# A change to a kernel

A Trainium2 kernel in raw Bass. Each change is traced through the code before it is run; then its result is given, and at the end why.

## The inputs

The reference program's inputs, by name, type and shape:

~~~text
x: float32 [8, 256, 256]
ctx_512: float32 [8, 64, 64]
L0_xattn_Wq: float32 [2048, 256]
L0_xattn_w_kc_q: float32 [16, 128, 192]
L0_xattn_w_kc_kv: float32 [16, 128, 64]
L0_xattn_W_qr: float32 [16, 192, 64]
L0_xattn_W_kr: float32 [16, 64, 64]
L0_xattn_Wo: float32 [256, 2048]
L0_ffn_w_gate_up: float32 [2048, 256]
L0_ffn_w_proj: float32 [256, 1024]
L1_xattn_Wq: float32 [2048, 256]
L1_xattn_w_kc_q: float32 [16, 128, 192]
L1_xattn_w_kc_kv: float32 [16, 128, 64]
L1_xattn_W_qr: float32 [16, 192, 64]
L1_xattn_W_kr: float32 [16, 64, 64]
L1_xattn_Wo: float32 [256, 2048]
L1_ffn_gate_w: float32 [8, 256]
L1_ffn_w1: float32 [8, 256, 176]
L1_ffn_w3: float32 [8, 256, 176]
L1_ffn_w2: float32 [8, 176, 256]
L1_ffn_sw1: float32 [256, 352]
L1_ffn_sw3: float32 [256, 352]
L1_ffn_sw2: float32 [352, 256]
L2_xattn_Wq: float32 [256, 256]
L2_xattn_Wkv_expand: float32 [512, 64]
L2_xattn_Wout: float32 [256, 256]
L2_ffn_Wg: float32 [704, 256]
L2_ffn_Wu: float32 [704, 256]
L2_ffn_Wd: float32 [256, 704]
L2_ffn_Wr: float32 [8, 256]
L2_ffn_Ag: float32 [8, 16, 256]
L2_ffn_Bg: float32 [8, 704, 16]
L2_ffn_Au: float32 [8, 16, 256]
L2_ffn_Bu: float32 [8, 704, 16]
L2_ffn_Ad: float32 [8, 16, 704]
L2_ffn_Bd: float32 [8, 256, 16]
L3_xattn_Wq: float32 [256, 256]
L3_xattn_Wkv_expand: float32 [512, 64]
L3_xattn_Wout: float32 [256, 256]
L3_ffn_gate_w: float32 [256, 8]
L3_ffn_gate_b: float32 [8]
L3_ffn_w1: float32 [8, 256, 1024]
L3_ffn_b1: float32 [8, 1024]
L3_ffn_w2: float32 [8, 1024, 256]
L3_ffn_b2: float32 [8, 256]
~~~

## The kernel

This version passes the check below. Parts that the changes do not touch are left out, as marked.

~~~python
from contextlib import ExitStack
import concourse.bass as bass
from concourse import mybir
F32 = mybir.dt.float32
BF16 = mybir.dt.bfloat16
ALU = mybir.AluOpType
ACT = mybir.ActivationFunctionType
AX = mybir.AxisListType
LAYERS = 8
P = 128
NB = 8
SQ = 256
D = 256
KC = D // P
# ... lines 15 to 24 left out
E = 8
# ... lines 26 to 33 left out
def ds(i, n):
    return bass.ds(i, n)
# ... lines 36 to 44 left out
def norm_tables(c, name):
# ... lines 46 to 50 left out
    with nc.Block() as block:
# ... lines 52 to 76 left out
        def _(act):
            act.wait_ge(n_var, 1)
            nc.scalar.activation(c.tmp0[:], c.tmp1[:], ACT.Sqrt).then_inc(n_std, 1)
class Attention:
    def __init__(self, c, ctx, name, fills, scale, causal):
# ... lines 82 to 84 left out
        sb = lambda n, s, d=F32: ctx.enter_context(nc.sbuf_tensor(f"{name}_{n}", s, d))
        self.sb = sb
        sem = lambda n: c.sem(f"{name}_{n}")
# ... lines 88 to 114 left out
    def head_dve(self, dve, b, p):
# ... lines 116 to 118 left out
        for t in range(2):
            nc.vector.tensor_scalar(self.xn[:, p, t, :], c.X[:, ds(2 * b + t, 1), :].rearrange("p a d -> p (a d)"),
                                    c.mean[:, ds(2 * b + t, 1)], c.rstd[:, ds(2 * b + t, 1)],
# ... lines 122 to 195 left out
    def tail_dve(self, dve, b, p):
        nc, c = self.nc, self.c
        dve.wait_ge(self.out_ready, b + 1)
        x = c.X[:, ds(2 * b, 2), :]
# ... lines 200 to 202 left out
        for t in range(2):
            ins = nc.vector.bn_stats(c.stats[:, ds(2 * b + t, 1), :].rearrange("p a s -> p (a s)"),
                                     c.X[:, ds(2 * b + t, 1), :].rearrange("p a d -> p (a d)"))
        ins.then_inc(self.added, 1)
    def run(self):
        nc = self.nc
        with nc.Block() as block:
            @block.tensor
            def _(pe):
                self.c.wait_loads(pe)
                credit(pe, self.scored, 1)
                credit(pe, self.p_filled, 1)
                def first(b, p):
                    self.head_pe(pe, b, p)
                    self.scores_pe(pe, b, p)
                def step(b, p):
                    self.head_pe(pe, b + 1, 1 - p)
                    self.scores_pe(pe, b + 1, 1 - p)
                    self.tail_pe(pe, b, p)
                pairs_of_steps(pe, first, step, lambda b, p: self.tail_pe(pe, b, p))
# ... lines 223 to 252 left out
class LatentAttention(Attention):
    def copy_context(self, dve, b, p):
        return self.nc.vector.tensor_copy(self.kv[:, p, :], self.c.BD[:, ds(b, 1), :].rearrange("p a l -> p (a l)"))
# ... lines 256 to 274 left out
class Attention0(LatentAttention):
# ... lines 276 to 310 left out
    def fold(self, raw_dram):
        nc, c = self.nc, self.c
        with ExitStack() as ctx:
            raw = ctx.enter_context(nc.sbuf_tensor("a0_raw", [P, 2, 2176], F32))
            Z = ctx.enter_context(nc.sbuf_tensor("a0_Z", [HALF, 4 * C], F32))
            Y = ctx.enter_context(nc.sbuf_tensor("a0_Y", [P, 2 * C], F32))
# ... lines 317 to 321 left out
            with nc.Block() as block:
                @block.sync
                def _(sp):
                    for p in range(2):
                        sp.dma_start(raw[:, p, :], raw_dram[p]).then_inc(loaded[p], 16)
                    with sp.Fori(1, NPAIR // 2) as i:
                        for p in range(2):
                            sp.wait_ge(f_ready, 2 * i + p - 1)
                            sp.dma_start(raw[:, p, :], raw_dram[ds(2 * i + p, 1)].rearrange("a p n -> p (a n)")
                                         ).then_inc(loaded[p], 16)
# ... lines 332 to 366 left out
                def _(act):
                    credit(act, f_copied, 1)
                    with act.Fori(0, NPAIR) as n:
                        act.wait_ge(z_ready, n + 1)
                        nc.scalar.activation(Z[:], PZ[0:HALF, 0:4 * C], ACT.Copy).then_inc(z_copied, 1)
                        act.wait_ge(y_ready, n + 1)
                        nc.scalar.activation(Y[:], PY[:, 0:2 * C], ACT.Copy).then_inc(y_copied, 1)
                        act.wait_ge(f_ready, n + 1)
                        nc.scalar.activation(self.NP[:, ds(n, 1), :].rearrange("p a d -> p (a d)"), PF,
                                             ACT.Copy).then_inc(f_copied, 1)
class Attention1(LatentAttention):
# ... lines 378 to 393 left out
        nc, n_ch = self.nc, self.NCH
        pe.wait_ge(self.evacuated, 9 * b + 1)
        for ch in range(n_ch):
# ... lines 397 to 432 left out
        for ch in range(self.NCH):
# ... lines 434 to 443 left out
    def fold(self, d):
        nc, c = self.nc, self.c
        with ExitStack() as ctx:
            raw = ctx.enter_context(nc.sbuf_tensor("a1_raw", [P, 2, 1536], F32))
            qkr = ctx.enter_context(nc.sbuf_tensor("a1_qkr", [C, 2 * H * HALF + H * C], F32))
            mask = ctx.enter_context(nc.sbuf_tensor("a1_mask", [P, 2, 2, P], F32))
# ... lines 450 to 453 left out
            with nc.Block() as block:
                @block.sync
                def _(sp):
                    for p in range(2):
                        sp.dma_start(raw[:, p, :], d["a1_raw"][p]).then_inc(loaded[p], 16)
                    sp.dma_start(qkr[:], d["a1_qkr"]).then_inc(q_loaded, 16)
                    sp.dma_start(mask[:].rearrange("p a c n -> p (a c n)"), d["a1_mask"]).then_inc(q_loaded, 16)
                    with sp.Fori(1, NPAIR // 2) as i:
                        for p in range(2):
                            sp.wait_ge(f_ready, 2 * i + p - 1)
                            sp.dma_start(raw[:, p, :], d["a1_raw"][ds(2 * i + p, 1)].rearrange("a p n -> p (a n)")
                                         ).then_inc(loaded[p], 16)
                    sp.dma_start(self.trig[:].rearrange("p a c n -> p (a c n)"), d["a1_trig"]).then_inc(t_loaded, 16)
                    sp.wait_ge(t_loaded, 16)
# ... lines 468 to 499 left out
                def _(dve):
                    dve.wait_ge(q_loaded, 32)
                    for j in range(NPAIR):
                        dve.wait_ge(g_ready, j + 1)
                        nc.vector.tensor_tensor(
                            self.G[:, j], self.SC[:, j % 2, 0:512].rearrange("p (c a n) -> p c a n", c=2, a=2),
                            mask[:, j % 2, :, None, :].to_broadcast([P, 2, 2, P]), ALU.mult).then_inc(g_masked, 1)
                @block.scalar
                def _(act):
                    credit(act, f_copied, 1)
                    with act.Fori(0, NPAIR) as n:
                        act.wait_ge(f_ready, n + 1)
                        for k in range(KC):
                            src = self.STG[:, k, 0:2 * CQ].rearrange("p (h a q) -> p h a q", h=2, a=2)
                            for ab in range(2):
                                nc.scalar.activation(
                                    self.M[:, k, ab, ds(n * CQ, CQ)].rearrange("p (h q) -> p h q", h=2),
                                    src[:, :, ab, :], ACT.Copy).then_inc(f_copied, 1)
                        nc.scalar.activation(self.NP[:, ds(n, 1), D:2 * D].rearrange("p a d -> p (a d)"),
                                             self.TR[:, 0, 0:D], ACT.Copy).then_inc(f_copied, 1)
class HeadAttention(Attention):
    def __init__(self, c, ctx, name):
        super().__init__(c, ctx, name, fills=2, scale=0.25, causal=True)
        self.W = self.sb("weights", [P, 1536])
# ... lines 524 to 531 left out
        self.w_loaded = c.sem(f"{name}_w_loaded")
    def load(self, w, mask):
        with self.nc.Block() as block:
            @block.sync
            def _(sp):
                sp.dma_start(self.W[:], w).then_inc(self.w_loaded, 16)
                sp.dma_start(self.mask[:], mask).then_inc(self.w_loaded, 16)
                sp.wait_ge(self.w_loaded, 32)
    def copy_context(self, dve, b, p):
        return self.nc.vector.tensor_copy(self.kv[0:C, p, :].rearrange("p (a l) -> p a l", a=2),
                                          self.c.ctxT[0:C, ds(b, 1), :].to_broadcast([C, 2, L]))
    def scores_pe(self, pe, b, p):
        nc = self.nc
        wq = self.W[:, 0:512].rearrange("p (k n) -> p k n", k=2)
        wk, wv = self.W[0:C, 512:768], self.W[0:C, 768:1024]
# ... lines 547 to 579 left out
    def values_pe(self, pe, b, p):
        nc = self.nc
        wo = self.W[:, 1024:1536].rearrange("p (g n) -> p g n", g=2)
# ... lines 583 to 597 left out
def transpose_x(c, name, XT, rows=None):
# ... lines 599 to 601 left out
    with ExitStack() as ctx:
        xn = ctx.enter_context(nc.sbuf_tensor(f"{name}_xn", [P, 2, 2, D], F32))
        PX = ctx.enter_context(nc.psum_tensor(f"{name}_px", [P, 2, 512], F32))
        with nc.Block() as block:
            @block.vector
            def _(dve):
                with dve.Fori(0, NB // 2) as i:
                    for p in range(2):
                        b = 2 * i + p
                        dve.wait_ge(filled, 2 + b - 1)
                        if rows is not None:
                            dve.wait_ge(stored[p], 16 * i + 16)
                        for t in range(2):
                            nc.vector.tensor_scalar(
                                xn[:, p, t, :], c.X[:, ds(2 * b + t, 1), :].rearrange("p a d -> p (a d)"),
                                c.mean[:, ds(2 * b + t, 1)], c.rstd[:, ds(2 * b + t, 1)],
                                ALU.subtract, ALU.mult).then_inc(normed, 1)
            if rows is not None:
                @block.sync
                def _(sp):
                    for p in range(2):
                        credit(sp, stored[p], 16)
                    with sp.Fori(0, NB // 2) as i:
                        for p in range(2):
                            b = 2 * i + p
                            sp.wait_ge(normed, 2 * b + 2)
                            sp.dma_start(rows[ds(b * SQ, SQ), :].rearrange("(t p) d -> p t d", p=P), xn[:, p]
                                         ).then_inc(stored[p], 16)
                    for p in range(2):
                        sp.wait_ge(stored[p], 16 * (NB // 2) + 16)
            @block.tensor
            def _(pe):
                credit(pe, filled, 2)
                with pe.Fori(0, NB // 2) as i:
                    for p in range(2):
                        b = 2 * i + p
                        pe.wait_ge(normed, 2 * b + 2)
                        pe.wait_ge(copied, 2 + b - 1)
                        for k in range(KC):
                            for t in range(2):
                                ins = nc.tensor.transpose(PX[:, p, (2 * k + t) * P:(2 * k + t + 1) * P],
                                                          xn[:, p, t, k * P:(k + 1) * P], c.ident[:])
                        ins.then_inc(filled, 1)
            @block.scalar
            def _(act):
                credit(act, copied, 2)
                with act.Fori(0, NB // 2) as i:
                    for p in range(2):
                        b = 2 * i + p
                        act.wait_ge(filled, 2 + b + 1)
                        nc.scalar.activation(XT[:, :, ds(b * SQ, SQ)], PX[:, p, :].rearrange("p (k s) -> p k s", k=KC),
                                             ACT.Copy).then_inc(copied, 1)
def gated(c, ctx, name, XT, W1, W3, W2, n_ch, comb=None, rms=False):
    nc = c.nc
    sb = lambda n, s: ctx.enter_context(nc.sbuf_tensor(f"{name}_{n}", s, F32))
# ... lines 657 to 673 left out
    with nc.Block() as block:
        @block.tensor
        def _(pe):
            def up(b, ch):
                n = n_ch * b + ch
                p = ch % 2
                x = lambda k: XT[:, k, ds(b * TB, TB)]
# ... lines 681 to 683 left out
                for k in range(KC):
                    ins = nc.tensor.matmul(PG[:, p, :], W1[:, k, cols], x(k), start=(k == 0), stop=(k == KC - 1))
# ... lines 686 to 690 left out
                if comb:
                    ins = nc.tensor.matmul(PC[:, p, :], sel[:, cols], combT[:, ds(b * TB, TB)], start=True, stop=True)
                ins.then_inc(up_ready, 1)
            def down(b, ch):
# ... lines 695 to 699 left out
                for t in range(TPB):
                    ins = nc.tensor.matmul(PY[:, t, :], HS[:, p, t * P:(t + 1) * P], W2[:, ch, :],
# ... lines 702 to 734 left out
        def _(dve):
# ... lines 736 to 739 left out
            with dve.Fori(0, NBLK) as b:
# ... lines 741 to 757 left out
                for t in range(TPB):
                    x = c.X[:, ds(TPB * b + t, 1), :].rearrange("p a d -> p (a d)")
# ... lines 760 to 765 left out
                for t in range(TPB):
                    nc.vector.bn_stats(c.stats[:, ds(TPB * b + t, 1), :].rearrange("p a s -> p (a s)"),
                                       c.X[:, ds(TPB * b + t, 1), :].rearrange("p a d -> p (a d)"))
# ... lines 769 to 771 left out
            def _(pool):
                with pool.Fori(0, NBLK) as b:
                    for ch in range(n_ch):
                        n, p = n_ch * b + ch, ch % 2
                        pool.wait_ge(h_done, n + 1)
                        if ch >= 2:
                            pool.wait_ge(down_done, n - 1)
                        nc.gpsimd.tensor_tensor(SQH[:, p, :], HS[:, p, :], HS[:, p, :], ALU.mult).then_inc(sq_done, 1)
def ternary_ffn(c, d):
# ... lines 781 to 783 left out
    with ExitStack() as ctx:
        XT = ctx.enter_context(nc.sbuf_tensor("f0_xT", [P, KC, NB * SQ], F32))
        WGU = ctx.enter_context(nc.sbuf_tensor("f0_wgu", [P, KC, 2 * F], F32))
        WP = ctx.enter_context(nc.sbuf_tensor("f0_wp", [P, F // P, D], F32))
        loaded, chain = c.sem("f0_loaded"), c.sem("f0_quant_chain")
        filled, copied = c.sem("f0_w_filled"), c.sem("f0_w_copied")
        with ExitStack() as q:
            raw = q.enter_context(nc.sbuf_tensor("f0_raw", [P, NG, 64], F32))
            w = q.enter_context(nc.sbuf_tensor("f0_w", [P, NG, 64], BF16))
            r = q.enter_context(nc.sbuf_tensor("f0_ratio", [P, NG, 64], BF16))
            m = q.enter_context(nc.sbuf_tensor("f0_below", [P, NG, 64], BF16))
            g = q.enter_context(nc.sbuf_tensor("f0_sum", [P, NG], F32))
            gn = q.enter_context(nc.sbuf_tensor("f0_threshold", [P, NG], F32))
            s = q.enter_context(nc.sbuf_tensor("f0_scale", [P, NG], BF16))
            idb = q.enter_context(nc.sbuf_tensor("f0_ident", [P, P], BF16))
            PW = q.enter_context(nc.psum_tensor("f0_pw", [P, 2, 1024], BF16))
            with nc.Block() as block:
                @block.sync
                def _(sp):
                    sp.dma_start(raw[:].rearrange("p g n -> p (g n)"), d["f0_w"]).then_inc(loaded, 16)
# ... lines 804 to 841 left out
                def _(act):
                    for f in range(6):
                        act.wait_ge(filled, f + 1)
                        if f < 4:
                            nc.scalar.activation(WGU[:, :, 512 * f:512 * (f + 1)],
                                                 PW[:, f % 2, :].rearrange("p (k n) -> p k n", k=KC), ACT.Copy
                                                 ).then_inc(copied, 1)
                        else:
                            nc.scalar.activation(WP[:, 4 * (f - 4):4 * (f - 3), :],
                                                 PW[:, f % 2, :].rearrange("p (j n) -> p j n", j=4), ACT.Copy
                                                 ).then_inc(copied, 1)
        transpose_x(c, "f0", XT)
        gated(c, ctx, "f0", XT, WGU[:, :, 0:F], WGU[:, :, F:2 * F], WP, F // P, rms=True)
def route(c, ctx, name, XT, gate, renorm, bias=None, transposed=False, by_slot=False,
          into=None):
    nc = c.nc
    sb = lambda n, s: ctx.enter_context(nc.sbuf_tensor(f"{name}_{n}", s, F32))
# ... lines 859 to 870 left out
    with ExitStack() as pctx:
        PL = pctx.enter_context(nc.psum_tensor(f"{name}_plogits", [P, NT, E], F32))
        PT = pctx.enter_context(nc.psum_tensor(f"{name}_pcomb", [P, 2, 512], F32))
        with nc.Block() as block:
# ... lines 875 to 891 left out
            def _(act):
                act.wait_ge(shifted, 1)
                nc.scalar.activation(Pr[:], Pr[:], ACT.Exp).then_inc(exped, 1)
                if transposed:
                    for f in range(NT // 4):
                        act.wait_ge(ct_filled, f + 1)
                        nc.scalar.activation(combT[:, 512 * f:512 * (f + 1)], PT[0:width, f % 2, :], ACT.Copy
                                             ).then_inc(ct_copied, 1)
# ... lines 900 to 952 left out
def moe_gated_ffn(c, d):
    nc = c.nc
    n_ch = 14
    with ExitStack() as ctx:
        sb = lambda n, s: ctx.enter_context(nc.sbuf_tensor(f"f1_{n}", s, F32))
        XT = sb("xT", [P, KC, NB * SQ])
        W1, W3, W2 = sb("w1", [P, KC, n_ch * P]), sb("w3", [P, KC, n_ch * P]), sb("w2", [P, n_ch, D])
        gate, sel = sb("router", [P, KC, E]), sb("sel", [E + 1, n_ch * P])
        loaded = c.sem("f1_loaded")
        with nc.Block() as block:
            @block.sync
            def _(sp):
                sp.dma_start(gate[:], d["f1_gate"]).then_inc(loaded, 16)
                sp.dma_start(sel[:], d["f1_sel"]).then_inc(loaded, 16)
                sp.dma_start(W1[:], d["f1_w1"]).then_inc(loaded, 16)
                sp.dma_start(W3[:], d["f1_w3"]).then_inc(loaded, 16)
                sp.dma_start(W2[:], d["f1_w2"]).then_inc(loaded, 16)
                sp.wait_ge(loaded, 80)
        transpose_x(c, "f1", XT)
        comb, combT = route(c, ctx, "f1", XT, gate, renorm=True, transposed=True)
        gated(c, ctx, "f1", XT, W1, W3, W2, n_ch, comb=(sel, combT))
def lora_ffn(c, d):
    nc = c.nc
    n_ch, R, SLOTS = 6, 16, 2
    F = n_ch * P
    with ExitStack() as ctx:
        sb = lambda n, s: ctx.enter_context(nc.sbuf_tensor(f"f2_{n}", s, F32))
# ... lines 980 to 988 left out
        with nc.Block() as block:
            @block.sync
            def _(sp):
                for t, n in ((gate, "gate"), (BB, "b"), (spread, "spread"), (AA, "a"), (WG, "wg"), (WU, "wu"),
                             (WD, "wd"), (AD, "ad"), (BD2, "bd")):
                    sp.dma_start(t[:], d[f"f2_{n}"]).then_inc(loaded, 16)
                sp.wait_ge(loaded, 144)
        transpose_x(c, "f2", XT)
        _, combT = route(c, ctx, "f2", XT, gate, renorm=False, transposed=True, by_slot=True)
# ... lines 998 to 1007 left out
        sem = lambda n: c.sem(f"f2_{n}")
# ... lines 1009 to 1016 left out
        with nc.Block() as block:
# ... lines 1018 to 1036 left out
            def _(act):
                for b in range(NBLK):
                    for i, src in ((0, PG), (1, PU)):
                        act.wait_ge(low_ready, 2 * b + i + 1)
                        if b:
                            act.wait_ge(low_masked, 4 * b)
                        nc.scalar.activation(LOW[:, i, :], src[:, 0, :], ACT.Copy, scale=2.0).then_inc(low_copied, 1)
                    for i in range(SLOTS):
                        act.wait_ge(w_ready, 2 * b + i + 1)
                        nc.scalar.activation(WM[:, i, b * TB:(b + 1) * TB], PA[:, i, :], ACT.Copy, scale=2.0
                                             ).then_inc(w_copied, 1)
            @block.vector
            def _(dve):
                for b in range(NBLK):
                    for i in range(2):
                        dve.wait_ge(low_copied, 2 * b + i + 1)
                        for slot, mask in ((0, PG), (1, PU)):
                            dve.wait_ge(low_ready, 2 * b + slot + 1)
                            nc.vector.tensor_tensor(TM[:, slot, i, b * TB:(b + 1) * TB], LOW[:, i, :], mask[:, 1, :],
                                                    ALU.mult).then_inc(low_masked, 1)
        def bank(ch, slot=None):
            return (3 * ch + (0 if slot is None else 1 + slot)) % 2
        with nc.Block() as block:
            @block.tensor
            def _(pe):
                def base(b, ch):
# ... lines 1063 to 1065 left out
                    for w, out in ((WG, PG), (WU, PU)):
                        for k in range(KC):
                            ins = nc.tensor.matmul(out[:, s, :], w[:, k, ch * P:(ch + 1) * P],
                                                   XT[:, k, ds(b * TB, TB)], start=(k == 0), stop=(k == KC - 1))
# ... lines 1070 to 1077 left out
                def expert(b, ch, e):
# ... lines 1079 to 1085 left out
                    for i, out in ((0, PG), (1, PU)):
                        ins = nc.tensor.matmul(out[:, s, :], BB[:, i, ch * P:(ch + 1) * P],
                                               TM[:, e, i, ds(b * TB, TB)], start=True, stop=True)
# ... lines 1089 to 1130 left out
            def _(dve):
                credit(dve, added, 1)
                with dve.Fori(0, NBLK) as b:
# ... lines 1134 to 1150 left out
                    for e in range(SLOTS):
                        dve.wait_ge(ea_done, NE * b + NE - 1 + e)
                        nc.vector.tensor_tensor(TA[:, e, :], PA[:, e, :], WM[:, e, ds(b * TB, TB)], ALU.mult
# ... lines 1154 to 1157 left out
                    for t in range(TPB):
                        x = c.X[:, ds(TPB * b + t, 1), :].rearrange("p a d -> p (a d)")
                        nc.vector.tensor_tensor(x, PY[:, t, :], x, ALU.add).then_inc(added, 1)
                    dve.wait_ge(added, 1 + TPB * b + TPB)
                    for t in range(TPB):
                        nc.vector.bn_stats(c.stats[:, ds(TPB * b + t, 1), :].rearrange("p a s -> p (a s)"),
                                           c.X[:, ds(TPB * b + t, 1), :].rearrange("p a d -> p (a d)"))
# ... lines 1165 to 1182 left out
def dispatch(c, ctx, name, comb):
    nc = c.nc
    NC2 = CHOICES * NT
    keep = lambda n, s, t: ctx.enter_context(nc.sbuf_tensor(f"{name}_{n}", s, t))
    token_at, place_of = keep("token_at", [P, NG], U32), keep("place_of", [P, NC2], U32)
    expert_of, weight = keep("expert_of", [P, NG], I32), keep("weight", [P, NC2], F32)
    with ExitStack() as tmp:
        sb = lambda n, s: tmp.enter_context(nc.sbuf_tensor(f"{name}_{n}", s, F32))
# ... lines 1191 to 1195 left out
        below, lanes, tile_starts, ids, before = part(P), part(P), part(NG + 1), part(NT), part(E * E)
# ... lines 1197 to 1212 left out
        with nc.Block() as block:
            @block.sync
            def _(sp):
                sp.dma_start(const[:], c.d["sort_const"]).then_inc(c_loaded, 16)
            @block.tensor
            def _(pe):
                pe.wait_ge(c_loaded, 16)
                pe.wait_ge(taken_ready, 1)
                flat = taken[:].rearrange("p t e -> p (t e)")
                nc.tensor.matmul(PR[:], below, flat, start=True, stop=True)
                nc.tensor.matmul(PS[:], ones[:], flat, start=True, stop=True).then_inc(ranked, 1)
                for n in range(NC2):
                    pe.wait_ge(spread_ready, n // (NC2 // n_parts) + 1)
                    ins = nc.tensor.matmul(PL[:], at_lane[:, n, :], in_tile[:, n, :], start=(n == 0),
                                           stop=(n == NC2 - 1))
                ins.then_inc(listed, 1)
# ... lines 1229 to 1303 left out
def combine(c, name, YS, place_of, weight, bias=None, stats=False, out=None):
    nc = c.nc
    RING = 8
    with ExitStack() as ctx:
        YG = ctx.enter_context(nc.sbuf_tensor(f"{name}_rows_back", [P, RING, D], F32))
# ... lines 1309 to 1313 left out
        with nc.Block() as block:
            @block.gpsimd
            def _(pool):
                for n, (t, ch) in enumerate(order):
                    r, col = n % RING, ch * NT + t
                    if n >= RING:
                        pool.wait_ge(used, n - RING + 1)
                    nc.gpsimd.indirect_dma_start(YG[:, r, :], None, YS, bass.IndirectOffsetOnAxis(
                        ap=place_of[:, col:col + 1], axis=0)).then_inc(back[r], 16)
# ... lines 1323 to 1325 left out
                def _(pe):
                    for g in range(NT // 2):
                        if g >= 4:
                            pe.wait_ge(bias_added, g - 3)
                        for i in range(2):
                            t = 2 * g + i
                            ins = nc.tensor.matmul(PB[:, g % 4, i, :], lhs[:, t * P:(t + 1) * P], rhs,
                                                   start=True, stop=True)
                        ins.then_inc(bias_ready, 1)
            @block.vector
            def _(dve):
                for n, (t, ch) in enumerate(order):
                    r, col = n % RING, ch * NT + t
                    x = c.X[:, t, :]
                    if bias and ch == 0 and t % 2 == 0:
                        dve.wait_ge(bias_ready, t // 2 + 1)
                        x2 = c.X[:, t:t + 2, :]
                        nc.vector.tensor_tensor(x2, x2, PB[:, (t // 2) % 4], ALU.add).then_inc(bias_added, 1)
                        dve.wait_ge(bias_added, t // 2 + 1)
                    dve.wait_ge(back[r], 16 * (n // RING) + 16)
                    if ch:
                        dve.wait_ge(used, n)
                    nc.vector.scalar_tensor_tensor(x, YG[:, r, :], weight[:, col:col + 1], x, ALU.mult, ALU.add
                                                   ).then_inc(used, 1)
                    if ch and stats:
                        dve.wait_ge(used, n + 1)
                        nc.vector.bn_stats(c.stats[:, t, :], x)
            if out is not None:
                stored = c.sem(f"{name}_stored")
                @block.sync
                def _(sp):
                    for b in range(NB):
                        sp.wait_ge(used, 2 * CHOICES * (b + 1))
                        sp.dma_start(out[b].rearrange("(t p) d -> p t d", p=P), c.X[:, 2 * b:2 * b + 2, :]
                                     ).then_inc(stored, 16)
                    sp.wait_ge(stored, 16 * NB)
# ... lines 1362 to 1376 stand in the diff
        YS = nc.dram_tensor("f3_results", (NG * P, D), F32, kind="Internal").ap()
        combT = sb("comb_t", [4 * E, NT * P])
        with nc.Block() as block:
            @block.sync
# ... lines 1381 to 1387 stand in the diff
            XT = r.enter_context(nc.sbuf_tensor("f3_xT", [P, KC, NB * SQ], F32))
            transpose_x(c, "f3", XT, rows=XN)
            route(c, r, "f3", XT, gate, renorm=True, bias=small[:, KC * E:KC * E + E], transposed=True, by_slot=True,
                  into=(comb, combT))
        token_at, place_of, expert_of, weight = dispatch(c, ctx, "f3", comb)
        with ExitStack() as m:
            mb = lambda n, s: m.enter_context(nc.sbuf_tensor(f"f3_{n}", s, F32))
            ps = lambda n, s: m.enter_context(nc.psum_tensor(f"f3_{n}", s, F32))
            XG, XGT, WS = mb("rows_in", [P, 2, D]), mb("rows_t", [P, 2, D]), mb("w_static", [P, 2, GELU_STATIC])
            HS, YB = mb("hidden", [P, 2, n_ch * P]), mb("rows_out", [P, 2, D])
            PX, PH, PY = ps("rows_p", [P, 2, 512]), ps("up", [P, 2, n_ch * P]), ps("down", [P, 2, 512])
            gathered, y_stored = [sem("gathered0"), sem("gathered1")], [sem("y_stored0"), sem("y_stored1")]
            x_read, xt_copied, w_copied = sem("x_read"), sem("rows_t_copied"), sem("w_copied")
            up_ready, h_done, down_done, y_copied = sem("up_ready"), sem("h_done"), sem("down_done"), sem("y_copied")
            which = lambda eng, g: eng.value_load(expert_of[0:1, ds(g, 1)], min_val=0, max_val=E - 1)
            with nc.Block() as block:
                @block.gpsimd
                def _(pool):
                    credit(pool, x_read, 2)
                    for g in range(NG):
                        pool.wait_ge(x_read, 2 + g - 1)
                        nc.gpsimd.indirect_dma_start(XG[:, g % 2, :], None, XN, bass.IndirectOffsetOnAxis(
# ... lines 1410 to 1416 stand in the diff
                        for k in range(KC):
                            ins = nc.tensor.transpose(PX[:, p, k * P:(k + 1) * P], XG[:, p, k * P:(k + 1) * P],
                                                      c.ident[:])
                        ins.then_inc(x_read, 1)
                    def up(g, p):
                        pe.wait_ge(xt_copied, g + 1)
                        pe.wait_ge(w_copied, g + 1)
                        for ch in range(n_ch):
                            for k in range(KC):
                                ins = nc.tensor.matmul(PH[:, p, ch * P:(ch + 1) * P],
                                                       WS[:, p, k * GELU_F + ch * P:k * GELU_F + (ch + 1) * P],
                                                       XGT[:, p, k * P:(k + 1) * P], start=(k == 0), stop=(k == KC - 1))
                            ins.then_inc(up_ready, 1)
                    def down(g, p):
                        e = which(pe, g)
# ... lines 1432 to 1438 stand in the diff
                        ins.then_inc(down_done, 1)
                    def first():
                        turn(0, 0, 0)
                        turn(1, 0, 1)
                        up(0, 0)
                    def step(g, i, p, more):
                        up(g + 1, 1 - p)
                        if more:
                            turn(g + 2, i + 1, p)
                        down(g, p)
                    piped_tiles(pe, first, step, lambda g, i, p: down(g, p))
                @block.scalar
                def _(act):
                    def copy(g, p):
                        act.wait_ge(x_read, 2 + g + 1)
                        nc.scalar.activation(XGT[:, p, :], PX[:, p, 0:D], ACT.Copy).then_inc(xt_copied, 1)
                    def gelu(g, p):
                        for ch in range(n_ch):
                            if ch % 4 == 0:
                                act.wait_ge(up_ready, n_ch * g + ch + 4)
                            if ch == 0 and not (isinstance(g, int) and g < 2):
                                act.wait_ge(down_done, g - 1)
                            b1 = WS[:, p, KC * GELU_F + ch:KC * GELU_F + ch + 1]
                            nc.scalar.activation(HS[:, p, ch * P:(ch + 1) * P], PH[:, p, ch * P:(ch + 1) * P],
                                                 ACT.Gelu_apprx_tanh, bias=b1).then_inc(h_done, 1)
                    def first():
                        copy(0, 0)
                        copy(1, 1)
                        gelu(0, 0)
                    def step(g, i, p, more):
                        gelu(g + 1, 1 - p)
                        if more:
                            copy(g + 2, p)
                    piped_tiles(act, first, step, lambda g, i, p: None)
                @block.vector
# ... lines 1474 to 1483 stand in the diff
                        dve.wait_ge(down_done, g + 1)
                        nc.vector.tensor_copy(YB[:, p, :], PY[:, p, 0:D]).then_inc(y_copied, 1)
                    def first():
                        copy_w(0, 0)
                        copy_w(1, 1)
                    def step(g, i, p, more):
                        if more:
                            dve.wait_ge(h_done, n_ch * g + n_ch)
                            copy_w(g + 2, p)
                        copy_y(g, i, p)
                    piped_tiles(dve, first, step, copy_y)
                @block.sync
                def _(sp):
                    def store_y(g, i, p):
                        sp.wait_ge(y_copied, 2 + g + 1)
                        sp.dma_start(YS[ds(g * P, P), :], YB[:, p, :]).then_inc(y_stored[p], 16)
                    all_tiles(sp, store_y)
                    sp.wait_ge(y_stored[0], 16 * (NG // 2 + 1) + 16)
                    sp.wait_ge(y_stored[1], 16 * (NG // 2) + 16)
        combine(c, "f3", YS, place_of, weight, bias=(combT, small[0:4 * E, KC * E + E:]), out=out)
def setup(c, d):
    nc = c.nc
    with ExitStack() as ctx:
        rot = ctx.enter_context(nc.sbuf_tensor("rot", [P, NB, L], F32))
        trig = ctx.enter_context(nc.sbuf_tensor("trig", [P, 2, L], F32))
        m_sem, a_sem, s_sem = c.sem("rope_products"), c.sem("rope_sum"), c.sem("bd_zero")
        with nc.Block() as block:
            @block.sync
            def _(sp):
                sp.dma_start(c.ident[:], d["ident"]).then_inc(c.loads, 16)
                sp.dma_start(c.ctxT[:].rearrange("p b l -> p (b l)"), d["ctxT"]).then_inc(c.loads, 16)
                sp.dma_start(rot[:].rearrange("p b l -> p (b l)"), d["ctxR"]).then_inc(c.loads, 16)
                sp.dma_start(trig[:].rearrange("p b l -> p (b l)"), d["trig_kv"]).then_inc(c.loads, 16)
                sp.dma_start(c.causal[:], d["causal"]).then_inc(c.loads, 16)
                sp.dma_start(c.order[:], d["order"]).then_inc(c.loads, 16)
                sp.dma_start(c.X[:], d["x"].rearrange("b (t p) d -> p (b t) d", p=P)).then_inc(c.x_loaded, 16)
# ... lines 1520 to 1534 left out
def recycle(c):
    nc = c.nc
    with nc.Block() as block:
        @block.gpsimd
        def _(pool):
            for s in c.handles:
                pool.sem_clear(s)
# ... lines 1542 to 1544 left out
def store(c, out):
    nc = c.nc
    stored = c.sem("stored")
    with nc.Block() as block:
        @block.sync
        def _(sp):
            sp.dma_start(out.rearrange("b (t p) d -> p (b t) d", p=P), c.X[:]).then_inc(stored, 16)
            sp.wait_ge(stored, 16)
def program(nc, d, out, layers):
    with ExitStack() as ctx:
# ... lines 1555 to 1558 left out
        def sem(name):
            c.handles.append(nc.alloc_semaphore(name=name))
            return c.handles[-1]
        c.sem = sem
        sb = lambda n, s, t=F32: ctx.enter_context(nc.sbuf_tensor(n, s, t))
# ... lines 1564 to 1568 left out
        c.causal = sb("causal", [P, L])
        c.stats = sb("stats", [P, NT, 6])
        c.mean, c.rstd = sb("mean", [P, NT]), sb("rstd", [P, NT])
        c.tmp0, c.tmp1 = sb("tmp0", [P, NT]), sb("tmp1", [P, NT])
        c.order = sb("order", [P, E])
        c.n_norm = [0]
        c.wait_loads = lambda eng: eng.wait_ge(c.loads, 96)
        setup(c, d)
        norm_tables(c, "n0")
        with ExitStack() as a:
            att = Attention0(c, a)
            att.fold(d["a0_raw"])
            att.run()
        if layers >= 2:
            norm_tables(c, "n1")
            ternary_ffn(c, d)
        if layers >= 3:
            norm_tables(c, "n2")
            with ExitStack() as a:
                att = Attention1(c, a)
                att.fold(d)
                att.run()
        if layers >= 4:
            norm_tables(c, "n3")
            moe_gated_ffn(c, d)
            recycle(c)
        if layers >= 5:
            norm_tables(c, "n4")
            with ExitStack() as a:
                att = HeadAttention(c, a, "a2")
                att.load(d["a2_w"], d["head_mask"])
                att.run()
        if layers >= 6:
            norm_tables(c, "n5")
# ... lines 1603 to 1608 stand in the diff
                att.run()
        if layers >= 8:
            norm_tables(c, "n7")
            moe_gelu_ffn(c, d, out)
        else:
            store(c, out)
def _layouts(inp):
    import numpy as np
    g = lambda n: np.asarray(inp[n])
    d = {"x": g("x")}
    def rows(*parts):
        parts = [p.reshape(p.shape[0], -1) for p in parts]
        o = np.zeros((P, sum(p.shape[1] for p in parts)), np.float32)
        at = 0
        for p in parts:
            o[:p.shape[0], at:at + p.shape[1]] = p
            at += p.shape[1]
        return o
    ctxT = g("ctx_512").transpose(2, 0, 1).reshape(C, NB * L)
    d["ctxT"] = np.concatenate([ctxT, ctxT])
    sw = np.concatenate([ctxT[C // 2:], ctxT[:C // 2]])
    d["ctxR"] = np.concatenate([sw, sw])
    d["ident"] = np.eye(P, dtype=np.float32)
    def rope(n, dim):
        inv = (1.0 / 10000.0 ** (np.arange(0, dim, 2, dtype=np.float32) / np.float32(dim))).astype(np.float32)
        f = np.arange(n, dtype=np.float32)[:, None] * inv[None, :]
        return np.repeat(np.sin(f), 2, -1).T.astype(np.float32), np.repeat(np.cos(f), 2, -1).T.astype(np.float32)
    s, co = rope(L, C)
    s = s.copy()
    s[:C // 2] *= -1
    d["trig_kv"] = np.concatenate([np.concatenate([co, co]), np.concatenate([s, s])], 1)
    m = np.zeros((P, L), np.float32)
    m[np.arange(L)[None, :] > np.arange(P)[:, None]] = -1e30
    d["causal"] = m
    Wq = g("L0_xattn_Wq").reshape(H, HK, D).transpose(1, 0, 2)
# ... lines 1644 to 1660 left out
    d["a1_qkr"] = np.concatenate([qr, kr], 1)
# ... lines 1662 to 1671 left out
    def by_k(w):
        return w.reshape(KC, P, -1).transpose(1, 0, 2)
    n1 = 14 * P
    pad = lambda w: np.concatenate([w, np.zeros((w.shape[0], n1 - w.shape[1]), np.float32)], 1)
    flat = lambda w: w.transpose(1, 0, 2).reshape(D, -1)
    d["f1_gate"] = by_k(g("L1_ffn_gate_w").T)
    d["f1_w1"] = by_k(pad(np.concatenate([flat(g("L1_ffn_w1")), g("L1_ffn_sw1")], 1)))
    d["f1_w3"] = by_k(pad(np.concatenate([flat(g("L1_ffn_w3")), g("L1_ffn_sw3")], 1)))
    w2 = pad(np.concatenate([g("L1_ffn_w2").reshape(-1, D), g("L1_ffn_sw2")], 0).T)
    d["f1_w2"] = w2.reshape(D, 14, P).transpose(2, 1, 0)
    row = np.minimum(np.arange(n1) // 176, E)
    d["f1_sel"] = (np.arange(E + 1)[:, None] == row[None, :]).astype(np.float32)
    d["order"] = np.tile(np.arange(E, 0, -1, dtype=np.float32), (P, 1))
    hm = (np.arange(P)[:, None] // 16 == np.arange(8)[None, :]).astype(np.float32)
    vm = np.zeros((P, 4, P), np.float32)
    for j in range(4):
        vm[:, j] = (2 * j + np.arange(P) // L)[:, None] == (np.arange(P) // 16)[None, :]
    d["head_mask"] = rows(hm, vm)
    for l in (2, 3):
        kv = g(f"L{l}_xattn_Wkv_expand").T
        d[f"a{l}_w"] = rows(by_k(g(f"L{l}_xattn_Wq").T), kv[:, :D], kv[:, D:], by_k(g(f"L{l}_xattn_Wout").T))
    F2 = 6 * P
    pad2 = lambda w: np.concatenate([w, np.zeros((w.shape[0], F2 - w.shape[1]), np.float32)], 1)
    d["f2_gate"] = by_k(g("L2_ffn_Wr").T)
    d["f2_wg"], d["f2_wu"] = by_k(pad2(g("L2_ffn_Wg").T)), by_k(pad2(g("L2_ffn_Wu").T))
    d["f2_wd"] = pad2(g("L2_ffn_Wd")).reshape(D, 6, P).transpose(2, 1, 0)
    d["f2_a"] = np.stack([by_k(g(f"L2_ffn_A{x}").reshape(P, D).T) for x in "gu"], 1)
    d["f2_b"] = np.stack([pad2(g(f"L2_ffn_B{x}").transpose(0, 2, 1).reshape(P, 704)) for x in "gu"], 1)
    d["f2_ad"] = pad2(g("L2_ffn_Ad").reshape(P, 704)).reshape(P, 6, P).transpose(2, 1, 0)
    d["f2_bd"] = g("L2_ffn_Bd").transpose(0, 2, 1).reshape(P, D)
    spread = np.zeros((4, E, 4, E, 16), np.float32)
    for q in range(4):
        spread[q, np.arange(E), q, np.arange(E)] = 1.0
    d["f2_spread"] = spread.reshape(4 * E, 4, P)
# ... lines 1706 to 1712 stand in the diff
    d["sort_const"] = rows((i[:, None] < i[None, :]).astype(np.float32),
                           np.tile(i.astype(np.float32) - P, (P, 1)),
                           np.tile(P * np.arange(NG + 1, dtype=np.float32), (P, 1)),
                           (P * np.arange(NT)[None, :] + i[:, None]).astype(np.float32),
                           np.tile((e[None, :] < e[:, None]).astype(np.float32).reshape(1, -1), (P, 1)))
    return d
def kernel(**inputs):
    import numpy as np
    import concourse.bacc as bacc
    from concourse.bass_utils import run_bass_kernel_spmd
    nc = bacc.Bacc("TRN2", target_bir_lowering=False, num_devices=1)
    arrays, aps = {}, {}
    for name, a in _layouts(inputs).items():
        a = np.ascontiguousarray(a)
        arrays[f"in_{name}"] = a
        aps[name] = nc.dram_tensor(f"in_{name}", a.shape, F32, kind="ExternalInput").ap()
    out = nc.dram_tensor("out_x", (NB, SQ, D), F32, kind="ExternalOutput").ap()
    program(nc, aps, out, LAYERS)
    r = run_bass_kernel_spmd(nc, [arrays], core_ids=[0])
    return r.results[0]["out_x"]
~~~

## The check

Each version is built for the chip and then run in the instruction-level simulator with its race detector on. The run must end, and the outputs must be finite and agree with the reference within bounds. A version can fail by a data race, a semaphore race, a deadlock, NaN or inf, wrong values, a read of memory that it has not written, or a refusal by the build. The simulator fills memory that was never written with NaN and refuses most reads of bytes that still belong to an earlier tile. The race detector takes semaphore waits and drains, with what follows from them, as order. Queue order serves between TensorE's matmuls and transposes, except in the row-tile case below; on another engine it does not order a compute instruction's write after an earlier compute instruction's read, whatever the distance. It also counts as data races, when nothing orders them, two engines on one PSUM bank and 32-partition quadrant, reads included; two matmuls from different row tiles of one tiling mode into one bank and quadrant; and two Pool instructions in which different Q7 cores both read or both write the same 16 partitions, the cores being counted from each operand's start partition. A wait on an engine's compute instruction covers its earlier compute instructions. Most reads of SBUF or PSUM bytes last written under another tensor's name are refused, padding included.

## Change 1, to the kernel above

~~~diff
--- before.py
+++ after.py
@@ -1362,15 +1362,23 @@
 GELU_F = 1024
 GELU_CH = GELU_F // P
 GELU_STATIC = KC * GELU_F + GELU_CH
-GELU_WC = GELU_STATIC + GELU_CH * D
+def gelu_up_weights(c, ctx, d):
+    nc = c.nc
+    c.gelu_up = ctx.enter_context(nc.sbuf_tensor("f3_w1", [P, E, GELU_STATIC], F32))
+    c.gelu_loaded = c.sem("f3_w_loaded")
+    with nc.Block() as block:
+        @block.sync
+        def _(sp):
+            for e in range(E):
+                sp.dma_start(c.gelu_up[:, e, :], d["f3_w1"][e]).then_inc(c.gelu_loaded, 16)
 def moe_gelu_ffn(c, d, out):
     nc = c.nc
     n_ch = GELU_CH
     with ExitStack() as ctx:
         sb = lambda n, s: ctx.enter_context(nc.sbuf_tensor(f"f3_{n}", s, F32))
         sem = lambda n: c.sem(f"f3_{n}")
-        W = sb("w", [P, E, GELU_WC])
-        s_loaded, w_loaded = sem("small_loaded"), sem("w_loaded")
+        W1, W2 = c.gelu_up, sb("w2", [P, E, n_ch * D])
+        s_loaded, w_loaded = sem("small_loaded"), c.gelu_loaded
         small = sb("small", [P, KC * E + E + D])
         gate = small[:, 0:KC * E].rearrange("p (k e) -> p k e", k=KC)
         XN = nc.dram_tensor("f3_rows", (NB * SQ, D), F32, kind="Internal").ap()
@@ -1381,7 +1389,7 @@
             def _(sp):
                 sp.dma_start(small[:], d["f3_small"]).then_inc(s_loaded, 16)
                 for e in range(E):
-                    sp.dma_start(W[:, e, :], d["f3_w"][e]).then_inc(w_loaded, 16)
+                    sp.dma_start(W2[:, e, :], d["f3_w2"][e]).then_inc(w_loaded, 16)
                 sp.wait_ge(s_loaded, 16)
         with ExitStack() as r:
             comb = sb("comb4", [P, NT, 4 * E])
@@ -1410,7 +1418,7 @@
                             ap=token_at[:, g:g + 1], axis=0)).then_inc(gathered[g % 2], 16)
                 @block.tensor
                 def _(pe):
-                    pe.wait_ge(w_loaded, 16 * E)
+                    pe.wait_ge(w_loaded, 2 * 16 * E)
                     credit(pe, y_copied, 2)
                     def turn(g, i, p):
                         pe.wait_ge(gathered[p], 16 * i + 16)
@@ -1432,7 +1440,7 @@
                         pe.wait_ge(h_done, n_ch * g + n_ch)
                         pe.wait_ge(y_copied, 2 + g - 1)
                         for ch in range(n_ch):
-                            w2 = W[:, ds(e, 1), GELU_STATIC + ch * D:GELU_STATIC + (ch + 1) * D]
+                            w2 = W2[:, ds(e, 1), ch * D:(ch + 1) * D]
                             ins = nc.tensor.matmul(PY[:, p, 0:D], HS[:, p, ch * P:(ch + 1) * P],
                                                    w2.rearrange("p a d -> p (a d)"),
                                                    start=(ch == 0), stop=(ch == n_ch - 1))
@@ -1474,10 +1482,10 @@
                 def _(dve):
                     for p in range(2):
                         credit(dve, y_stored[p], 16)
-                    dve.wait_ge(w_loaded, 16 * E)
+                    dve.wait_ge(w_loaded, 2 * 16 * E)
                     def copy_w(g, p):
                         e = which(dve, g)
-                        nc.vector.tensor_copy(WS[:, p, :], W[:, ds(e, 1), 0:GELU_STATIC].rearrange("p a d -> p (a d)")
+                        nc.vector.tensor_copy(WS[:, p, :], W1[:, ds(e, 1), :].rearrange("p a d -> p (a d)")
                                               ).then_inc(w_copied, 1)
                     def copy_y(g, i, p):
                         dve.wait_ge(y_stored[p], 16 * i + 16)
@@ -1603,6 +1611,7 @@
             lora_ffn(c, d)
         if layers >= 7:
             norm_tables(c, "n6")
+            gelu_up_weights(c, ctx, d)
             with ExitStack() as a:
                 att = HeadAttention(c, a, "a3")
                 att.load(d["a3_w"], d["head_mask"])
@@ -1706,7 +1715,7 @@
     w1 = g("L3_ffn_w1").reshape(E, KC, P, 1024).transpose(0, 2, 1, 3).reshape(E, P, -1)
     w2 = g("L3_ffn_w2").reshape(E, 8, P, D).transpose(0, 2, 1, 3).reshape(E, P, -1)
     b1 = g("L3_ffn_b1").reshape(E, 8, P).transpose(0, 2, 1)
-    d["f3_w"] = np.concatenate([w1, b1, w2], 2)
+    d["f3_w1"], d["f3_w2"] = np.concatenate([w1, b1], 2), w2
     b2 = np.concatenate([np.zeros((2 * E, D), np.float32), g("L3_ffn_b2"), g("L3_ffn_b2")])
     d["f3_small"] = rows(by_k(g("L3_ffn_gate_w")), np.broadcast_to(g("L3_ffn_gate_b"), (P, E)), b2)
     i, e = np.arange(P), np.arange(E)
~~~

### Trace

1. The hunks in order.
 - Constants: `GELU_WC` goes. `gelu_up_weights` is new: SBUF tensor `f3_w1` [P, 8, 2056], semaphore `f3_w_loaded`, eight SP loads with no wait.
 - `moe_gelu_ffn`: `W` is replaced by `W1 = c.gelu_up` and a new `W2` `f3_w2` [P, 8, 2048]; `w_loaded` becomes the shared semaphore.
 - Its SP block: eight loads into `W2` from `d["f3_w2"][e]`.
 - Tensor and vector: waits go from `16 * E` to `2 * 16 * E`.
 - `down`: `w2` slices `W2` from column `ch * D`. `copy_w`: reads all of `W1[:, ds(e, 1), :]`.
 - `program`: a call between `norm_tables(c, "n6")` and attention `a3`.
 - `_layouts`: `f3_w` is split into `f3_w1` and `f3_w2`.

2. Shapes. `GELU_STATIC` = 2 * 1024 + 8 = 2056. On the host, `w1` is (8, 128, 2048) and `b1` (8, 128, 8), so `d["f3_w1"]` is (8, 128, 2056) and `[e]` matches `c.gelu_up[:, e, :]` of [128, 2056]. `w2` is (8, 128, 8 * 256) = (8, 128, 2048), matching `W2[:, e, :]`. `kernel` makes one DRAM tensor per key of `_layouts` under `in_{name}`, so both new keys exist and `f3_w` has no printed reader left. The concatenation order w1 then b1 keeps the bias at `KC * GELU_F + ch` = 2048 + ch, where `gelu` reads it in `WS`.

3. Indices of `down`. Formerly column 2056 + ch * 256 of the joint row; now ch * 256 of the `W2` row. For ch = 0 the slice is 0:256, for ch = 3 768:1024, for ch = 7 1792:2048, the last column exactly. The expert register from `which` is bounded 0 to 7, and the middle dimension has 8. The operand is SBUF fp32 on 128 partitions, moving with 256 columns into `PY[:, p, 0:D]`, 1 KiB of one bank. Legal, and the bytes chosen are those of the old w2 part.

4. `copy_w`. The source `W1[:, ds(e, 1), :]` flattens to [128, 2056] and the target `WS[:, p, :]` is [128, 2056]. Element counts agree, both in SBUF on VectorE. The waits around it (`h_done` at `n_ch * g + n_ch` before slot p is refilled) are untouched: for g = 0, slot 0 is rewritten only once all eight activations of tile 0, which read its bias, have finished. Those activations wait `up_ready`, so the matmuls reading that `WS` slot are over too.

5. Semaphore count. Does 256 equal the increments? `gelu_up_weights` gives 8 * 16 = 128 and the later block 8 * 16 = 128. Nothing else printed increments it. A DMA raises its semaphore engine by engine, so partial values prove nothing, and the Trainium skill's DMA page warns that two DMAs sharing one semaphore can fill each other's count. Would a mixture satisfy 256 early? No: 256 is the whole sum, so every one of the sixteen loads must have posted all its increments. No smaller threshold on `f3_w_loaded` remains; both consumers were raised. Had either kept 128, it could have passed with `W2` unfinished.

6. Clears and names. Is the semaphore cleared between its increments and the wait? `recycle(c)` is called under `layers >= 4`, before `gelu_up_weights` allocates its handle, and no printed call follows it. `c.sem("f3_w_loaded")` takes the very name that `sem("w_loaded")` formerly formed, and that call is gone, so the name occurs once. The tensor names `f3_w1` and `f3_w2` differ from `f3_w_static` and the other printed f3 names.

7. Lifetime of `f3_w1`. It is entered on `ctx` of `program`, passed as the argument, not on `a` or on the stack of `lora_ffn`. The attention stack `a` opens after it and closes before layer 8, so release stays last in, first out. While eight loads are in flight through attention `a3`, their target remains allocated, and no attention tensor may sit on it. Inside `moe_gelu_ffn` the local `ctx` shadows only the name; `c.gelu_up` stays live.

8. Loads against former users of those bytes. Could a load land on storage that `lora_ffn` still reads? `lora_ffn` ends its Blocks, and a whole `norm_tables` Block follows, before the new SP block. In lora's last Block the printed chain runs matmuls to vector adds to `added` to `bn_stats`, and normalisation consumes `c.stats`. The SP loads of lora itself are closed by `sp.wait_ge(loaded, 144)`. The remaining lines of both Blocks are left out. The printed program allocates storage anew after each Block, with no handoff semaphore in view such as between `lora_ffn` and `att.load`'s `sp.dma_start(self.W[:], w)`, so Block ends must order the engines for scoped storage to mean anything. The new loads begin at that same boundary, on the same queue, though over more bytes. No printed access crosses it.

9. In-flight loads against attention. `att.load` issues two more SP DMAs but waits on its own `w_loaded` handle `a3_w_loaded` at 32, both of its loads. Completion is not FIFO per issuing engine, but nothing uses these 32 as proof about `f3_w1`. DRAM sources are read only.

10. Written before read, under the right name. `W1` is written whole as `f3_w1` in eight rows, and first read by `copy_w(0, 0)` after `dve.wait_ge(w_loaded, 2 * 16 * E)`. `W2` is written whole as `f3_w2` and first read in `down`, on PE, after its 256 wait. Of the weights, `up` on PE reads only `WS`, after `w_copied`.

11. Hang question. Who must run before the 256 wait? Both groups are issued by SP with no wait in front of any, in Blocks that come before the gather Block. So the count arrives whatever the compute engines do. Each DMA has 128 rows of about 8 KiB, over 16 engines, far from the 65,535 descriptor limit.

12. Space. Layer 8 holds 65,792 + 65,536 = 131,328 bytes per partition of weights, the same as the old 8 * 4104 * 4. Layer 7 gains 65,792 bytes while attention is live. The total of attention is left out; the printed parts are small (weights 6,144 bytes, `X` 16,384), and 208 KiB is about usable, so the sum leaves around 140 KiB for the rest. An attention working set of that size is not suggested by any printed shape.

13. Weighing. The riskiest new access is the `copy_w` read of `W1`, loaded a layer earlier and never awaited where it was issued; `dve.wait_ge(w_loaded, 2 * 16 * E)` closes it, since 256 needs all sixteen loads. What stays open is the unprinted attention footprint and the unprinted Block tails. The forecast is that the version passes.

Verdict before the run: it passes the check (chance of passing: 91 in 100).

### Result

The version passed the check.

## Why change 1 passed

A near version read memory that it had not written, or went out of bounds:

~~~text
RuntimeError: Attempt to read data for sbuf tensor f3_w (id: 151) accessed memory that's potentially conflicting with
  - f3_w_early (line 1370, 
~~~

From that version to this one (the hunks that bear on the fault; 3 others are left out):

~~~diff
--- before.py
+++ after.py
@@ -1363,19 +1363,13 @@
 GELU_CH = GELU_F // P
 GELU_STATIC = KC * GELU_F + GELU_CH
-GELU_WC = GELU_STATIC + GELU_CH * D
-GELU_EARLY = 6
-def gelu_weights(c, ctx, d, experts):
+def gelu_up_weights(c, ctx, d):
     nc = c.nc
-    early = experts[0] == 0
-    W = ctx.enter_context(nc.sbuf_tensor("f3_w_early" if early else "f3_w",
-                                         [P, len(experts) if early else E, GELU_WC], F32))
-    if early:
-        c.gelu_loaded = c.sem("f3_w_loaded")
+    c.gelu_up = ctx.enter_context(nc.sbuf_tensor("f3_w1", [P, E, GELU_STATIC], F32))
+    c.gelu_loaded = c.sem("f3_w_loaded")
     with nc.Block() as block:
         @block.sync
         def _(sp):
-            for e in experts:
-                sp.dma_start(W[:, e, :], d["f3_w"][e]).then_inc(c.gelu_loaded, 16)
-    return W
+            for e in range(E):
+                sp.dma_start(c.gelu_up[:, e, :], d["f3_w1"][e]).then_inc(c.gelu_loaded, 16)
 def moe_gelu_ffn(c, d, out):
     nc = c.nc
@@ -1384,5 +1378,5 @@
         sb = lambda n, s: ctx.enter_context(nc.sbuf_tensor(f"f3_{n}", s, F32))
         sem = lambda n: c.sem(f"f3_{n}")
-        W = gelu_weights(c, ctx, d, range(GELU_EARLY, E))
+        W1, W2 = c.gelu_up, sb("w2", [P, E, n_ch * D])
         s_loaded, w_loaded = sem("small_loaded"), c.gelu_loaded
         small = sb("small", [P, KC * E + E + D])
@@ -1395,4 +1389,6 @@
             def _(sp):
                 sp.dma_start(small[:], d["f3_small"]).then_inc(s_loaded, 16)
+                for e in range(E):
+                    sp.dma_start(W2[:, e, :], d["f3_w2"][e]).then_inc(w_loaded, 16)
                 sp.wait_ge(s_loaded, 16)
         with ExitStack() as r:
@@ -1487,8 +1483,8 @@
                     for p in range(2):
                         credit(dve, y_stored[p], 16)
-                    dve.wait_ge(w_loaded, 16 * E)
+                    dve.wait_ge(w_loaded, 2 * 16 * E)
                     def copy_w(g, p):
                         e = which(dve, g)
-                        nc.vector.tensor_copy(WS[:, p, :], W[:, ds(e, 1), 0:GELU_STATIC].rearrange("p a d -> p (a d)")
+                        nc.vector.tensor_copy(WS[:, p, :], W1[:, ds(e, 1), :].rearrange("p a d -> p (a d)")
                                               ).then_inc(w_copied, 1)
                     def copy_y(g, i, p):
@@ -1616,6 +1612,6 @@
         if layers >= 7:
             norm_tables(c, "n6")
+            gelu_up_weights(c, ctx, d)
             with ExitStack() as a:
-                gelu_weights(c, a, d, range(GELU_EARLY))
                 att = HeadAttention(c, a, "a3")
                 att.load(d["a3_w"], d["head_mask"])
~~~

The easiest break was the lifetime and name of weights loaded one layer early. Here `gelu_up_weights(c, ctx, d)` is called before `with ExitStack() as a:`, so `c.gelu_up = ctx.enter_context(...)` places `f3_w1` on the stack of `program`. Attention cannot be given its bytes, and `W1, W2 = c.gelu_up, sb("w2", ...)` reads the same tensor that the eight loads filled. `W2` is filled under its own name by the added loop, and `dve.wait_ge(w_loaded, 2 * 16 * E)` asks for 256, the sum of all sixteen loads.

The near version called `gelu_weights(c, a, d, range(GELU_EARLY))`. `f3_w_early` held experts 0 to 5 on the stack `a` and was released with it. `moe_gelu_ffn` then made another tensor, `f3_w`, with room for all eight but loaded only experts 6 and 7. Rows 0 to 5 of `f3_w` were never written under that name, and the message says its bytes conflict with `f3_w_early`. The reader is likely `copy_w`; the message does not name it. The deciding rule is the check's: most reads of SBUF or PSUM bytes last written under another tensor's name are refused.

The trace in hindsight. The forecast was right. Step 7 decided it, with step 10: the tensor sits on the `ctx` of `program`, outlives `a`, and is read under the name it was loaded under. Step 5 rightly recounts 128 + 128 = 256.

Step 12 is false in one figure: "the sum leaves around 140 KiB". 65,792 + 6,144 + 16,384 = 88,320 bytes, and about 208 KiB less that leaves about 122 KiB.

Steps 8 and 12 rested on left-out lines: the tails of the earlier Blocks and the attention footprint. The pass settles both for the check: the build found space, and the detector reported no race between the early loads and earlier users of those bytes. What a chip does was not run.

To carry over. When a weight load is moved ahead of a layer, check that the tensor loaded is the very one read later and is held on a stack that outlives the layer between. When its loads are split over two places on one semaphore, with no wait in front of any, check that each consumer waits for the full sum.
